# A change to a kernel

A Trainium2 kernel in raw Bass. Each change is traced through the code before it is run; then its result is given, and at the end why.

## The inputs

From the reference program:

~~~python
kernel_name = 'mk_macaron_d2_jaxref_r8_3f34ee'
~~~

The reference program's inputs, by name, type and shape:

~~~text
L0_attn_X: float32 [8, 256, 128]
L0_attn_Wq: float32 [128, 1024]
L0_attn_Wk: float32 [128, 256]
L0_attn_Wv: float32 [128, 256]
L0_attn_Wo: float32 [1024, 128]
L0_ffn_Wg: float32 [128, 8]
L0_ffn_bg: float32 [8]
L0_ffn_W0: float32 [8, 128, 512]
L0_ffn_b0: float32 [8, 512]
L0_ffn_W1: float32 [8, 128, 512]
L0_ffn_b1: float32 [8, 512]
L0_ffn_W2: float32 [8, 512, 128]
L0_ffn_b2: float32 [8, 128]
L1_attn_w: float32 [128]
L1_attn_u: float32 [128]
L1_attn_rk: float32 [128]
L1_attn_rv: float32 [128]
L1_attn_rr: float32 [128]
L1_attn_crk: float32 [128]
L1_attn_crr: float32 [128]
L1_attn_Wk: float32 [128, 128]
L1_attn_Wv: float32 [128, 128]
L1_attn_Wr: float32 [128, 128]
L1_attn_Wck: float32 [512, 128]
L1_attn_Wcv: float32 [128, 512]
L1_attn_Wcr: float32 [128, 128]
L1_attn_ln1_g: float32 [128]
L1_attn_ln1_b: float32 [128]
L1_attn_ln2_g: float32 [128]
L1_attn_ln2_b: float32 [128]
L1_ffn_W1: float32 [8, 128, 512]
L1_ffn_b1: float32 [8, 512]
L1_ffn_W2: float32 [8, 512, 128]
L1_ffn_b2: float32 [8, 128]
L1_ffn_gate_W: float32 [128, 8]
L1_ffn_shared_W: float32 [128, 128]
L1_ffn_shared_b: float32 [128]
L1_ffn_gamma: float32 [128]
L1_ffn_beta: float32 [128]
~~~

## The kernel

This version passes the check below. Parts that the changes do not touch are left out, as marked.

~~~python
import concourse.bass as bass
from concourse import mybir
from contextlib import ExitStack
F32 = mybir.dt.float32
R32 = mybir.dt.float32r
U32 = mybir.dt.uint32
I32 = mybir.dt.int32
ALU = mybir.AluOpType
ACT = mybir.ActivationFunctionType
AX = mybir.AxisListType
P = 128
B, T, D = 8, 256, 128
NT = B * T // P
NBLK = 4
TPB = NT // NBLK
BC = TPB * P
E = 8
HC = 4
EPS = 1e-5
TS = P
NTILE = (2 * NT * P + E * (TS - 1)) // TS
NA = -(-NTILE // 2) * 2
SLOTS_BASE = 2 * NT * P
WSLOTS, XSLOTS, PIECES, LAG = 5, 6, 4, 3
BEHIND = 3
GLU_COLS = 3 * 512 + 2 * HC + 1
MLP_COLS = 2 * 512 + HC + 1
HD, KVH = 64, 4
QW, SINK, WK = 29, 4, 60
QB = -(-T // QW)
KEYS = SINK + WK
ROWS = 4 * QW
# ... lines 33 to 39 stand in the diff
MASKED = -3.0e38
TINY = 1.1754943508222875e-38
KW, VW, RW, CKW, CRW, CVW, RWKV_COLS = 0, 128, 256, 384, 896, 1024, 1536
C_W, C_U, C_RK, C_RV, C_RR, C_CRK, C_CRR, C_G1, C_B1, C_G2, C_B2, N_COLS = range(12)
NEG_INF = -1e38
class Moe:
    def __init__(self, name, gated):
# ... lines 47 to 57 left out
def signals_of_one_use(kind, what):
    if kind in ("glu", "mlp"):
        per = {"_up": HC * NTILE, "_act": HC * NTILE, "_hid": HC * NTILE, "_dn": HC * NTILE, "_gT": NTILE, "_xt": NTILE,
               "_ysb": NTILE, "_yT": NTILE, "_yo": NTILE, "_xn_out": 16 * NBLK, "_logits": 1, "_scattered": 16 * NTILE, "_incl": 1, "_offs": 1,
               "_te": 1, "_onehot": PIECES, "_table": 1, "_idx": 1, "_gap": 1, "_tanh": 1}
        for i in range(WSLOTS):
            per[f"_w_in{i}"] = 16 * turns_of(WSLOTS, i)
        for i in range(XSLOTS):
            per[f"_xg_in{i}"] = 16 * turns_of(XSLOTS, i)
        for b in range(NBLK):
            per[f"_y_in0{b}"] = per[f"_y_in1{b}"] = 16
        return per.get(what, NBLK)
    return NBLK
OF_ONE_KIND = ("_act", "_shared", "_shared_act", "_out_var", "_out_rstd")
class Stage:
    def __init__(self, kind, use, moe_use):
        self.kind, self.use, self.moe_use = kind, use, moe_use
    def shared(self, what):
        return self.kind in ("glu", "mlp") and what not in OF_ONE_KIND
    def __add__(self, what):
        return ("moe" if self.shared(what) else self.kind) + what
    def at(self, what, value):
        return value + (self.moe_use if self.shared(what) else self.use) * signals_of_one_use(self.kind, what)
def later(value):
    return not isinstance(value, int) or value > 0
def build_program(nc, x_in, glu_pack, glu_gate, glu_gate_b, mlp_pack, mlp_gate, mlp_shared, mlp_rows,
                  attn_pack, rwkv_pack, rwkv_cols, out, stages=("glu", "attn", "glu", "mlp", "rwkv", "mlp")):
    ctx = ExitStack()
    with ctx:
        def sb(name, shape, dt=F32):
            return ctx.enter_context(nc.sbuf_tensor(name, shape, dt))
        sems = {}
        def sem(name):
            if name not in sems:
                sems[name] = ctx.enter_context(nc.semaphore(name))
            return sems[name]
        x_tok = sb("x_tok", [P, NT, D])
        ident = sb("ident", [P, P])
        one = sb("one", [P, 1])
        neghalf = sb("neghalf", [P, TPB])
        stats = sb("stats", [P, 2, TPB, 6])
        meanvar = sb("meanvar", [P, 2, TPB, 2])
        var_eps = sb("var_eps", [P, 2, TPB])
# ... lines 101 to 106 stand in the diff
        TR = TRS[0]
        YD = [banks[4][:, 0:TS], banks[5][:, 0:TS]]
        XT, YO = banks[6][:, 0:TS], banks[7][:, 0:TS]
        OFFS, TOTS, TABLE = banks[4][:, 0:E], banks[4][:, E:2 * E], banks[4][:, 64:64 + NA]
        tri = sb("tri", [P, P])
        ones_sq = sb("ones_sq", [P, P])
# ... lines 113 to 147 left out
        mask = sb("mask", [P, 3, KEYS], R32)
        ident_r = sb("ident_r", [P, P], R32)
        wo_raw = sb("wo_raw", [P, ATTN_COLS - OCOL])
        ah = sb("attn_hi", [P, OCOL], R32)
        al = sb("attn_lo", [P, OCOL], R32)
        row_at = sb("row_at", [P, 2])
        key_at = sb("key_at", [P, KEYS])
        seen = sb("seen", [P, 3, KEYS])
        def shared_place(*tensors):
            with ExitStack() as place:
                return [place.enter_context(nc.sbuf_tensor(n, s, d)) for n, s, d in tensors]
        xm_tok, xT_sb, wt, eq_a, oh_a, oh_b, xg, xt, act_ring, hid, yt, yo, y_in, sh_tok = shared_place(
            ("xm_tok", [P, NT, D], F32), ("xT_sb", [P, NBLK, BC], F32), ("weights", [P, WSLOTS, GLU_COLS], F32),
            ("eq_a", [P, 2 * NT, NA], F32), ("oh_a", [P, 2 * NT, NA], R32), ("oh_b", [P, 2 * NT, P], R32),
# ... lines 162 to 178 stand in the diff
            ("mix_f", [P, 1024], F32), ("mix_hi", [P, 2, 1024], R32), ("mix_lo", [P, 2, 1024], R32),
            ("cv_hi", [P, 512], R32), ("cv_lo", [P, 512], R32),
            ("xs_hi", [P, B, T + 1], R32), ("xs_lo", [P, B, T + 1], R32), ("xin", [P, NT, D], F32),
            ("xf", [P, 2, T], F32), ("kf", [P, B, T], F32), ("vf", [P, B, T], F32), ("sr", [P, B, T], F32),
            ("mm", [P, 2, T + 1], F32), ("pp", [P, 2, T + 1], F32), ("aa", [P, 2, T + 1], F32),
            ("t1", [P, 2, T], F32), ("t2", [P, 2, T], F32), ("ss", [P, 2, T], F32), ("gap_kp", [P, B, T], F32),
            ("q_mix", [P, 2, T], F32), ("zf", [P, B, T], F32), ("relu", [P, 2, BC], F32), ("kc", [P, 2, BC], F32),
            ("kc_hi", [P, 2, BC], R32), ("kc_lo", [P, 2, BC], R32), ("sig_c", [P, BC], F32), ("out_c", [P, BC], F32))
        y_mix = kf
        order = [(Stage(kind, stages[:n].count(kind), sum(k in ("glu", "mlp") for k in stages[:n])), kind)
                 for n, kind in enumerate(stages)]
# ... lines 190 to 199 left out
        def rstd_pool(pool, st, name, n, slot=0):
# ... lines 201 to 203 left out
        def three(pe, dst, w_h, w_l, v_h, v_l, start=True, stop=True):
            nc.tensor.matmul(dst, w_h, v_h, start=start, stop=False)
            nc.tensor.matmul(dst, w_h, v_l, start=False, stop=False)
            return nc.tensor.matmul(dst, w_l, v_h, start=False, stop=stop)
        def moments(v, st, name, src, slot=0):
            for t in range(TPB):
                ins = nc.vector.bn_stats(stats[:, slot, t, :], src(t))
# ... lines 211 to 216 left out
        def normalise(v, st, name, src, n, slot=0, dst=None):
            v.wait_ge(sem(st + name + "_rstd"), st.at(name + "_rstd", n + 1))
            dst = dst or (lambda t: xn_tok[:, slot, t, :])
            for t in range(TPB):
                ins = nc.vector.tensor_scalar(dst(t), src(t), meanvar[:, slot, t, 0:1], rstd[:, slot, t:t + 1],
                                              ALU.subtract, ALU.mult)
            return ins
        def layernorm(v, st, name, src, n, dst=None):
            moments(v, st, name, src)
            return normalise(v, st, name, src, n, 0, dst)
        def tile_weights(sp, n, st, m, j):
            slot = j % WSLOTS
            pack = glu_pack if m.gated else mlp_pack
            if j >= WSLOTS:
                sp.wait_ge(sem(st + "_ysb"), st.at("_ysb", j - WSLOTS + 1))
            e = sp.value_load(te_i[0:1, j:j + 1], min_val=0, max_val=E - 1)
            sp.dma_start(wt[:, slot, 0:m.cols], pack[:, bass.ds(e * m.cols, m.cols)]).then_inc(
                sem(st + f"_w_in{slot}"), 16)
        def moe_sp(sp, n, st, m):
            for b in range(NBLK):
                sp.wait_ge(sem(st + "_in_norm"), st.at("_in_norm", b + 1))
                sp.dma_start(xn_dram.ap().rearrange("(t p) d -> p t d", p=P)[:, TPB * b:TPB * (b + 1), :],
                             xm_tok[:, TPB * b:TPB * (b + 1), :]).then_inc(sem(st + "_xn_out"), 16)
            sp.wait_ge(sem(st + "_te"), st.at("_te", 1))
            for j in range(NTILE):
                tile_weights(sp, n, st, m, j)
# ... lines 243 to 248 stand in the diff
                    sp.dma_start(y_in[:, k, TPB * b:TPB * (b + 1), :], src[:, k, :, :]).then_inc(
                        sem(st + f"_y_in{k}{b}"), 16)
        def gather(pool, n, st, m, j):
            slot = j % XSLOTS
            if j >= XSLOTS:
                pool.wait_ge(sem(st + "_gT"), st.at("_gT", j - XSLOTS + 1))
            pool.indirect_dma_start(
                out=xg[:, slot, :], out_offset=None, in_=xn_dram.ap()[:, :],
                in_offset=bass.IndirectOffsetOnAxis(ap=gidx[:, j:j + 1], axis=0)).then_inc(
                sem(st + f"_xg_in{slot}"), 16)
        def scatter(pool, n, st, m, j):
            pool.wait_ge(sem(st + "_yo"), st.at("_yo", j + 1))
            pool.indirect_dma_start(
                out=y_dram.ap()[:, :], out_offset=bass.IndirectOffsetOnAxis(ap=sidx[:, j:j + 1], axis=0),
                in_=yo[:, j, :], in_offset=None, bounds_check=SLOTS_BASE - 1, oob_is_err=False).then_inc(
                sem(st + "_scattered"), 16)
        def attn_weights(pool):
            pool.wait_ge(sem("attn_in"), 16)
            for c in range(OCOL // 512):
                cols = slice(c * 512, (c + 1) * 512)
                pool.tensor_tensor(ah[:, cols], attn_raw[:, cols], one[:, :].broadcast_to([P, 512]),
                                   ALU.mult).then_inc(sem("attn_w_ready"), 1)
                pool.wait_ge(sem("attn_w_ready"), 2 * c + 1)
                pool.tensor_tensor(al[:, cols], attn_raw[:, cols], ah[:, cols].bitcast(F32),
                                   ALU.subtract).then_inc(sem("attn_w_ready"), 1)
# ... lines 274 to 292 left out
        def moe_act(act, n, st, m):
            def enter(b):
                act.wait_ge(sem(st + "_xT"), st.at("_xT", b + 1))
                act.activation(xT_sb[:, b, :], TRS[b % 2][:, :], ACT.Copy).then_inc(sem(st + "_xT_sb"), 1)
# ... lines 297 to 300 left out
            if not m.gated:
                for b in range(NBLK):
                    act.wait_ge(sem(st + "_shared"), st.at("_shared", b + 1))
                    act.activation(sh_tok[:, TPB * b:TPB * (b + 1), :],
                                   banks[b][:, :].rearrange("p (t d) -> p t d", d=D), ACT.Gelu).then_inc(
                        sem(st + "_shared_act"), 1)
            def tile_in(j):
# ... lines 308 to 310 left out
                act.activation(xt[:, j % 2, :], XT, ACT.Copy).then_inc(sem(st + "_xt"), 1)
# ... lines 312 to 431 left out
        def moe_dve(v, n, st, m):
# ... lines 433 to 456 left out
            for k in range(2):
                link(nc.vector.tensor_reduce(top[:, k, :], logits[:, :, :].rearrange(flip), AX.X, ALU.max))
                if k:
                    nc.vector.tensor_tensor(gap[:, :], top[:, 0, :], top[:, 1, :], ALU.subtract).then_inc(
# ... lines 461 to 495 left out
            per = 2 * NT // PIECES
            for i in range(PIECES):
# ... lines 498 to 503 left out
                nc.vector.tensor_tensor(oh_a[:, us, :], eq_a[:, us, :], code[:, us].unsqueeze(2).broadcast_to(hi),
                                        ALU.mult).then_inc(sem(st + "_onehot"), 1)
# ... lines 506 to 512 left out
            if not m.gated:
                for b in range(NBLK):
                    tb = slice(TPB * b, TPB * (b + 1))
                    v.wait_ge(sem(st + "_shared_act"), st.at("_shared_act", b + 1))
                    nc.vector.tensor_scalar_mul(sh_tok[:, tb, :], sh_tok[:, tb, :], 0.5)
                    link(nc.vector.tensor_tensor(x_tok[:, tb, :], x_tok[:, tb, :],
                                                 half_beta[:, :].unsqueeze(1).broadcast_to([P, TPB, D]), ALU.add))
            def chunk(j, c):
# ... lines 521 to 526 left out
                nc.vector.scalar_tensor_tensor(
                    hid[:, k % 4, :], banks[k % 4][:, TS:2 * TS],
                    wt[:, j % WSLOTS, m.bias_lin + c:m.bias_lin + c + 1],
                    act_ring[:, k % 4, :], ALU.add, ALU.mult).then_inc(sem(st + "_hid"), 1)
# ... lines 531 to 540 left out
            def mixed(b):
                v.wait_ge(sem(st + f"_y_in0{b}"), st.at(f"_y_in0{b}", 16))
                v.wait_ge(sem(st + f"_y_in1{b}"), st.at(f"_y_in1{b}", 16))
                for k in range(2):
                    for t in range(TPB * b, TPB * (b + 1)):
                        onto = x_tok if m.gated else sh_tok
                        ins = nc.vector.scalar_tensor_tensor(onto[:, t, :], y_in[:, k, t, :], w_tok[:, k, t:t + 1],
                                                             onto[:, t, :], ALU.mult, ALU.add)
# ... lines 549 to 558 left out
            def out_norm(b):
                tb = slice(TPB * b, TPB * (b + 1))
# ... lines 561 to 563 left out
                link(nc.vector.tensor_tensor(sh_tok[:, tb, :], sh_tok[:, tb, :],
                                             half_gamma[:, :].unsqueeze(1).broadcast_to(spread), ALU.mult))
                nc.vector.tensor_tensor(x_tok[:, tb, :], x_tok[:, tb, :], sh_tok[:, tb, :], ALU.add).then_inc(
                    x_done(n), 1)
            out_moments(0)
            for b in range(NBLK):
                if b + 1 < NBLK:
# ... lines 571 to 578 stand in the diff
            whole, rest = divmod(number, NI)
# ... lines 580 to 620 stand in the diff
                    if q == 0 and i + 1 < NBLK:
# ... lines 622 to 635 stand in the diff
                if kind == "K":
                    return
                act.wait_ge(sem(st + "_proj"), st.at("_proj", number + 1))
                bank = banks[5 + number % 2]
                if kind == "Q":
                    own = q_sb[:, i % 2, :, j // 4, j % 4, :].rearrange("p (s q) w -> p s q w", s=2)
                    tok = bank[:, :].rearrange("p (s t) -> p s t", s=2)
                    whole, rest = (QB - 1) * QW, T - (QB - 1) * QW
                    act.activation(own[:, :, 0:QB - 1, :], tok[:, :, 0:whole].rearrange("p s (q w) -> p s q w", w=QW),
# ... lines 645 to 655 stand in the diff
                if u >= 4:
                    act.wait_ge(sem(st + "_probsT"), st.at("_probsT", u - 3))
                act.activation(probs[0:ROWS, u % 4, :, :], scores[0:ROWS, u % 2, :, :], ACT.Exp).then_inc(
                    sem(st + "_exp"), 1)
            def turned(u):
                act.wait_ge(sem(st + "_probsT"), st.at("_probsT", u + 1))
                if u >= 2:
                    act.wait_ge(sem(st + "_y"), st.at("_y", u - 1))
                act.activation(probsT[:, u % 2, :], banks[2 + u % 2][:, 0:4 * ROWS], ACT.Copy).then_inc(
                    sem(st + "_probsT_read"), 1)
            def mixed(u):
                i, q = u // QB, u % QB
                act.wait_ge(sem(st + "_y"), st.at("_y", u + 1))
                if q == 0 and i:
                    act.wait_ge(sem(st + "_wo_T"), st.at("_wo_T", i))
                act.activation(y_sb[:, :, :, q * QW:(q + 1) * QW].rearrange("p s j w -> p (s j) w"),
                               banks[4][:, 0:4 * ROWS].rearrange("p (g w) -> p g w", w=QW), ACT.Copy).then_inc(
                    sem(st + "_y_read"), 1)
            def leave(i):
                act.wait_ge(sem(st + "_wo_T"), st.at("_wo_T", i + 1))
                act.activation(wo_T[:, :], banks[7][:, :], ACT.Copy).then_inc(sem(st + "_wo_T_read"), 1)
            act.wait_ge(sem(st + "_pad"), st.at("_pad", PADS))
            enter(0)
            for item in ITEMS:
                project(0, item)
            for i in range(NBLK):
                for q in range(QB):
                    u = QB * i + q
# ... lines 684 to 686 left out
                    for item in slot[0:1]:
                        project(i + 1, item)
                    exponent(u)
                    for item in slot[1:]:
                        project(i + 1, item)
# ... lines 692 to 703 left out
        def attn_pe(pe, n, st, m):
            def enter(i):
                pe.wait_ge(sem(st + "_in_norm"), st.at("_in_norm", i + 1))
                if i:
                    pe.wait_ge(sem(st + "_xl"), st.at("_xl", i))
                if i >= 3:
                    pe.wait_ge(x_done(n), x_at(n, i - 2))
                for t in range(TPB):
                    ins = nc.tensor.transpose(banks[7][:, t * P:(t + 1) * P], xn_tok[:, i % 2, t, :], ident[:, :])
                ins.then_inc(sem(st + "_xT"), 1)
            def project(i, item):
                number = NI * i + ITEMS.index(item)
                kind, j = item[0], int(item[1])
                if number >= 2:
# ... lines 718 to 741 stand in the diff
                if u >= 2:
# ... lines 743 to 749 stand in the diff
                for s in range(2):
                    for p2 in range(2):
                        at = s * 256 + p2 * P
                        ins = nc.tensor.matmul(bank[0:ROWS, at:at + P],
                                               q_sb[:, i % 2, QB * s + q, p2, :, :].rearrange("p r w -> p (r w)"),
                                               k_sb[:, i % 2, QB * s + q, p2, :, :].rearrange("p h k -> p (h k)"),
                                               start=False, stop=s == 1 and p2 == 1)
                ins.then_inc(sem(st + "_scores"), 1)
            def turn(u):
                pe.wait_ge(sem(st + "_probs"), st.at("_probs", u + 1))
                if u >= 2:
                    pe.wait_ge(sem(st + "_probsT_read"), st.at("_probsT_read", u - 1))
                for g in range(4):
                    ins = nc.tensor.transpose(banks[2 + u % 2][:, g * ROWS:(g + 1) * ROWS],
                                              probs[0:ROWS, u % 4, 2 * g:2 * g + 2, :].rearrange("p h k -> p (h k)"),
                                              ident[0:ROWS, 0:ROWS])
# ... lines 766 to 771 stand in the diff
                for s in range(2):
                    for p2 in range(2):
                        g = 2 * s + p2
                        ins = nc.tensor.matmul(banks[4][:, g * ROWS:(g + 1) * ROWS], v_sb[:, i % 2, s, q, p2, :],
                                               probsT[:, u % 2, g * ROWS:(g + 1) * ROWS], start=True, stop=True)
                ins.then_inc(sem(st + "_y"), 1)
            def leave(i):
                pe.wait_ge(sem(st + "_y_read"), st.at("_y_read", QB * (i + 1)))
                pe.wait_ge(sem(st + "_xl"), st.at("_xl", min(i + 3, NBLK)))
                if i:
                    pe.wait_ge(x_done(n), x_at(n, i))
                for j in range(8):
                    ins = nc.tensor.matmul(banks[7][:, :], wo_raw[:, j * P:(j + 1) * P],
                                           y_sb[:, :, j, 0:T], start=j == 0, stop=j == 7)
                ins.then_inc(sem(st + "_wo_T"), 1)
                pe.wait_ge(sem(st + "_wo_T_read"), st.at("_wo_T_read", i + 1))
                for t in range(TPB):
                    ins = nc.tensor.transpose(banks[7][:, t * P:(t + 1) * P], wo_T[:, t * P:(t + 1) * P], ident[:, :])
# ... lines 790 to 796 left out
            for item in ITEMS:
                project(0, item)
            for i in range(NBLK):
                for q in range(QB):
                    u = QB * i + q
# ... lines 802 to 804 left out
                    if i + 1 < NBLK:
                        for item in attn_items(i)[q]:
                            project(i + 1, item)
# ... lines 808 to 819 left out
        def attn_dve(v, n, st, m):
            def enter(i):
                v.wait_ge(x_done(n - 1), x_at(n - 1, i + 1))
                if i >= 2:
                    v.wait_ge(sem(st + "_xT"), st.at("_xT", i - 1))
                moments(v, st, "_in", lambda t: x_tok[:, TPB * i + t, :])
                normalise(v, st, "_in", lambda t: x_tok[:, TPB * i + t, :], i, 0,
# ... lines 827 to 847 stand in the diff
                sc = banks[u % 2][0:ROWS, :].rearrange("p (h k) -> p h k", k=KEYS)
                link(nc.vector.tensor_reduce(rowmax[0:ROWS, u % 2, :], sc, AX.X, ALU.max))
                if u >= 2:
                    v.wait_ge(sem(st + "_exp"), st.at("_exp", u - 1))
                nc.vector.tensor_tensor(scores[0:ROWS, u % 2, :, :], sc,
                                        rowmax[0:ROWS, u % 2, :].unsqueeze(2).broadcast_to(wide),
                                        ALU.subtract).then_inc(sem(st + "_centred"), 1)
            def sums(u):
                v.wait_ge(sem(st + "_exp"), st.at("_exp", u + 1))
                link(nc.vector.tensor_reduce(rowsum[0:ROWS, u % 2, :], probs[0:ROWS, u % 4, :, :], AX.X, ALU.add))
                link(nc.vector.tensor_scalar_max(rowsum[0:ROWS, u % 2, :], rowsum[0:ROWS, u % 2, :], TINY))
                if u >= 4:
                    v.wait_ge(sem(st + "_probs"), st.at("_probs", u - 3))
                nc.vector.reciprocal(rowinv[0:ROWS, u % 4, :], rowsum[0:ROWS, u % 2, :]).then_inc(sem(st + "_rowinv"), 1)
            def leave(i):
                v.wait_ge(sem(st + "_wo"), st.at("_wo", i + 1))
                xb = x_tok[:, TPB * i:TPB * (i + 1), :]
# ... lines 865 to 874 stand in the diff
                    centre(u)
                    if q == 0 and i + 1 < NBLK:
                        enter(i + 1)
                    if q == 1 and i + 1 < NBLK:
# ... lines 879 to 887 stand in the diff
            leave(NBLK - 1)
        def rwkv_sp(sp, n, st, m):
            if n:
                sp.wait_ge(x_done(n - 1), x_at(n - 1, NBLK))
            sp.dma_start(mix_raw[:, :], rwkv_pack).then_inc(sem(st + "_raw_in"), 16)
            sp.dma_start(mix_cols[:, :], rwkv_cols).then_inc(sem(st + "_raw_in"), 16)
        def rwkv_pool(pool, n, st, m):
            if n:
                pool.wait_ge(x_done(n - 1), x_at(n - 1, NBLK))
            zero = [(xs_h[:, :, 0:1].bitcast(F32), 0.0), (xs_l[:, :, 0:1].bitcast(F32), 0.0), (mm[:, :, 0:1], NEG_INF),
                    (pp[:, :, 0:1], NEG_INF), (aa[:, :, 0:1], 0.0)]
            for k, (x, value) in enumerate(zero):
                pool.memset(x, value).then_inc(sem(st + "_pad"), 1)
                pool.wait_ge(sem(st + "_pad"), st.at("_pad", k + 1))
# ... lines 902 to 909 left out
        def seqs(b):
            return slice(2 * b, 2 * b + 2)
        def two(ap):
            return ap.rearrange("p (s t) -> p s t", s=2)
        def rwkv_act(act, n, st, m):
            act.wait_ge(sem(st + "_raw_in"), st.at("_raw_in", 32))
            def affine_hi(bank, g, name, count):
                act.wait_ge(sem(st + name + "T"), st.at(name + "T", count + 1))
                if count:
                    act.wait_ge(sem(st + name + "_lo"), st.at(name + "_lo", count))
                act.activation(xf[:, :, :], two(bank[:, :]), ACT.Identity, scale=mix_cols[:, g:g + 1],
                               bias=mix_cols[:, g + 1:g + 2]).then_inc(sem(st + name + "_f"), 1)
                act.wait_ge(sem(st + name + "_f"), st.at(name + "_f", count + 1))
                act.activation(xs_h[:, seqs(count), 1:T + 1], xf[:, :, :], ACT.Copy).then_inc(
                    sem(st + name + "_hi"), 1)
            for b in range(NBLK):
                affine_hi(TR, C_G1, "_xa", b)
                for j, (dst, f) in enumerate(((kf, ACT.Copy), (vf, ACT.Copy), (sr, ACT.Sigmoid))):
                    act.wait_ge(sem(st + "_kvr"), st.at("_kvr", 3 * b + j + 1))
                    act.activation(dst[:, seqs(b), :], two(banks[j][:, :]), f).then_inc(sem(st + "_kvr_read"), 1)
# ... lines 930 to 943 left out
            def head(b):
                affine_hi(banks[7], C_G2, "_xb", b)
            def body(b):
# ... lines 947 to 949 left out
                act.activation(sig_c[:, :], banks[2][:, :], ACT.Sigmoid).then_inc(sem(st + "_sig_c"), 1)
                for c in range(HC):
# ... lines 952 to 955 left out
                    act.activation(relu[:, k % 2, :], banks[k % 2][:, :], ACT.Relu).then_inc(sem(st + "_relu"), 1)
# ... lines 957 to 959 left out
                    act.activation(kc_h[:, k % 2, :], kc[:, k % 2, :], ACT.Copy).then_inc(sem(st + "_kc_hi"), 1)
# ... lines 961 to 965 left out
        def rwkv_pe(pe, n, st, m):
# ... lines 967 to 977 left out
            pe.wait_ge(sem(st + "_pad"), st.at("_pad", 5))
            for b in range(NBLK):
# ... lines 980 to 986 left out
                for j, c in enumerate((KW, VW, RW)):
                    if later(3 * (b - 1) + j + 1):
                        pe.wait_ge(sem(st + "_kvr_read"), st.at("_kvr_read", 3 * (b - 1) + j + 1))
                    shifted(banks[j][:, :], slice(c, c + P), b).then_inc(sem(st + "_kvr"), 1)
            def head(b):
# ... lines 992 to 1002 left out
                transposes(banks[7], lambda t: xn_tok[:, 0, t, :]).then_inc(sem(st + "_xbT"), 1)
            def body(b):
# ... lines 1005 to 1009 left out
                shifted(banks[2][:, :], slice(CRW, CRW + P), b).then_inc(sem(st + "_cr"), 1)
                def up(c):
# ... lines 1012 to 1014 left out
                    shifted(banks[k % 2][:, :], slice(CKW + c * P, CKW + (c + 1) * P), b).then_inc(sem(st + "_ck"), 1)
# ... lines 1016 to 1040 left out
        def rwkv_dve(v, n, st, m):
# ... lines 1042 to 1055 left out
            nc.vector.tensor_tensor(cv_l[:, :], mix_raw[:, CVW:RWKV_COLS], cv_h[:, :].bitcast(F32),
                                    ALU.subtract).then_inc(sem(st + "_w_ready"), 1)
            def rest(name, b):
                v.wait_ge(sem(st + name + "_hi"), st.at(name + "_hi", b + 1))
                nc.vector.tensor_tensor(xs_l[:, seqs(b), 1:T + 1], xf[:, :, :], xs_h[:, seqs(b), 1:T + 1].bitcast(F32),
                                        ALU.subtract).then_inc(sem(st + name + "_lo"), 1)
# ... lines 1062 to 1070 left out
            v.wait_ge(sem(st + "_pad"), st.at("_pad", 5))
            for b in range(NBLK):
# ... lines 1073 to 1099 left out
                nc.vector.tensor_tensor(vv, vv, aa[:, :, 0:T], ALU.subtract).then_inc(sem(st + "_va"), 1)
            for b in range(NBLK):
                y, z = y_mix[:, seqs(b), :], zf[:, seqs(b), :]
                v.wait_ge(sem(st + "_q"), st.at("_q", b + 1))
                link(nc.vector.tensor_tensor(z, q_mix[:, :, :], vf[:, seqs(b), :], ALU.mult))
                link(nc.vector.tensor_tensor(z, z, y, ALU.add))
                nc.vector.tensor_tensor(z, z, sr[:, seqs(b), :], ALU.mult).then_inc(sem(st + "_z"), 1)
# ... lines 1107 to 1118 left out
            def body(b):
                for c in range(HC):
# ... lines 1121 to 1124 left out
                    nc.vector.tensor_tensor(kc[:, k % 2, :], relu[:, k % 2, :], relu[:, k % 2, :], ALU.mult).then_inc(
                        sem(st + "_kc"), 1)
                    v.wait_ge(sem(st + "_kc_hi"), st.at("_kc_hi", k + 1))
                    nc.vector.tensor_tensor(kc_l[:, k % 2, :], kc[:, k % 2, :], kc_h[:, k % 2, :].bitcast(F32),
                                            ALU.subtract).then_inc(sem(st + "_kc_lo"), 1)
# ... lines 1130 to 1133 left out
                nc.vector.tensor_tensor(out_c[:, :], banks[4 + b % 2][:, :], sig_c[:, :], ALU.mult).then_inc(
# ... lines 1135 to 1151 left out
        def _(sp):
            for b in range(NBLK):
                sp.dma_start(x_tok[:, TPB * b:TPB * (b + 1), :],
                             x_in.rearrange("b (t p) d -> p (b t) d", p=P)[:, TPB * b:TPB * (b + 1), :]).then_inc(
                    sem("x_loaded"), 16)
            sp.dma_start(gate_raw["glu"][:, :], glu_gate).then_inc(sem("small_in"), 16)
            sp.dma_start(gate_raw["mlp"][:, :], mlp_gate).then_inc(sem("small_in"), 16)
            sp.dma_start(shared_raw[:, :], mlp_shared).then_inc(sem("small_in"), 16)
            sp.dma_start(gate_bias[:, :], glu_gate_b.broadcast_to([P, E])).then_inc(sem("small_in"), 16)
            sp.dma_start(half_gamma[:, :], mlp_rows[0:1, :].broadcast_to([P, D])).then_inc(sem("small_in"), 16)
# ... lines 1162 to 1167 stand in the diff
            for n, (st, kind) in enumerate(order):
                parts[kind][1](sp, n, st, parts[kind][0])
            for b in range(NBLK):
                sp.wait_ge(x_done(len(order) - 1), x_at(len(order) - 1, b + 1))
                sp.dma_start(out.rearrange("b (t p) d -> p (b t) d", p=P)[:, TPB * b:TPB * (b + 1), :],
                             x_tok[:, TPB * b:TPB * (b + 1), :]).then_inc(sem("stored"), 16)
            sp.wait_ge(sem("stored"), 16 * NBLK)
        @block.gpsimd
        def _(pool):
            pool.memset(ident[:, :], 0.0).then_inc(sem("ident_zero"), 1)
            pool.memset(one[:, :], 1.0)
# ... lines 1179 to 1197 left out
            pool.iota(key_at[:, :], pattern=[[1, KEYS]], base=-SINK, channel_multiplier=0,
# ... lines 1199 to 1203 left out
            for n, (st, kind) in enumerate(order):
                parts[kind][2](pool, n, st, parts[kind][0])
        @block.scalar
        def _(act):
            for n, (st, kind) in enumerate(order):
                parts[kind][3](act, n, st, parts[kind][0])
        @block.tensor
        def _(pe):
            pe.wait_ge(sem("ident_set"), 1)
            for n, (st, kind) in enumerate(order):
# ... lines 1214 to 1219 stand in the diff
            v.wait_ge(sem("tables_set"), 8)
            v.wait_ge(sem("ident_set"), 1)
            nc.vector.tensor_copy(ident_r[:, :], ident[:, :])
            for r in range(1, 4):
                link(nc.vector.tensor_scalar(row_at[:, 1:2], row_at[:, 0:1], float(QW), float(-QW),
                                             ALU.is_ge, ALU.mult))
                link(nc.vector.tensor_tensor(row_at[:, 0:1], row_at[:, 0:1], row_at[:, 1:2], ALU.add))
            nc.vector.tensor_scalar(seen[:, 0, :], key_at[:, :], row_at[:, 0:1], None, ALU.is_ge)
            link(nc.vector.tensor_scalar_add(row_at[:, 1:2], row_at[:, 0:1], float(LEFT)))
            link(nc.vector.tensor_scalar(seen[:, 1, :], key_at[:, :], row_at[:, 1:2], None, ALU.is_le))
            link(nc.vector.tensor_tensor(seen[:, 2, :], seen[:, 0, :], seen[:, 1, :], ALU.mult))
            for q in range(2):
                link(nc.vector.tensor_scalar(seen[:, q, :], key_at[:, :], float(SINK + LEFT - QW * q), None, ALU.is_ge))
                link(nc.vector.tensor_tensor(seen[:, q, :], seen[:, q, :], seen[:, 2, :], ALU.mult))
            nc.vector.memset(seen[:, 1:3, 0:SINK], 1.0)
            link(nc.vector.tensor_scalar_add(row_at[:, 1:2], row_at[:, 0:1], -float(SINK)))
            link(nc.vector.tensor_scalar(seen[:, 0, 0:SINK], key_at[:, 0:SINK], row_at[:, 1:2], None, ALU.is_le))
            nc.vector.tensor_scalar(mask[:, :, :], seen[:, :, :], -1.0, -HIDDEN, ALU.add, ALU.mult).then_inc(
# ... lines 1238 to 1241 left out
            for n, (st, kind) in enumerate(order):
                parts[kind][5](v, n, st, parts[kind][0])
def _layout(i):
# ... lines 1245 to 1247 left out
    def col(v):
        return v.reshape(-1, 128).T
    def pack(ups, down, biases):
        per = []
        for e in range(E):
            down_e = down[e].reshape(HC, 128, 128).transpose(1, 0, 2).reshape(128, 512)
            per.append(np.concatenate([u[e] for u in ups] + [down_e] + [col(b[e]) for b in biases], axis=1))
        return np.ascontiguousarray(np.concatenate(per, axis=1))
# ... lines 1256 to 1258 left out
    wq = a("L0_attn_Wq").reshape(D, 2, 2, 4, HD).transpose(0, 1, 3, 2, 4).reshape(D, 1024)
    wo = a("L0_attn_Wo").reshape(2, 2, 4, HD, D).transpose(1, 3, 0, 2, 4).reshape(D, 1024)
    attn = np.concatenate([wq, a("L0_attn_Wk"), a("L0_attn_Wv"), wo], axis=1)
    cv = a("L1_attn_Wcv").T.reshape(HC, 128, 128).transpose(1, 0, 2).reshape(128, 512)
    rwkv = np.concatenate([a("L1_attn_Wk").T, a("L1_attn_Wv").T, a("L1_attn_Wr").T, a("L1_attn_Wck").T,
                           a("L1_attn_Wcr").T, cv], axis=1)
    cols = np.stack([a("L1_attn_" + n) for n in ("w", "u", "rk", "rv", "rr", "crk", "crr", "ln1_g", "ln1_b", "ln2_g",
                                                 "ln2_b")], axis=1)
    rows = np.stack([a("L1_ffn_gamma"), a("L1_ffn_beta")])
    return {
        "x_in": a("L0_attn_X"), "glu_pack": glu, "glu_gate": a("L0_ffn_Wg"), "glu_gate_b": a("L0_ffn_bg")[None, :],
        "mlp_pack": mlp, "mlp_gate": a("L1_ffn_gate_W"), "mlp_shared": shared, "mlp_rows": rows,
# ... lines 1271 to 1282 left out
~~~

## The check

Each version is built for the chip and then run in the instruction-level simulator with its race detector on. The run must end, and the outputs must be finite and agree with the reference within bounds. A version can fail by a data race, a semaphore race, a deadlock, NaN or inf, wrong values, a read of memory that it has not written, or a refusal by the build. The simulator fills memory that was never written with NaN and refuses most reads of bytes that still belong to an earlier tile.

## Change 1, to the kernel above

~~~diff
--- before.py
+++ after.py
@@ -33,7 +33,7 @@
 LEFT = WK - QW
 XAW = LEFT + QB * QW
 QPAD = QB * QW
-PADS = 16
+PADS = 8
 HIDDEN = -(2.0 ** 126)
 ATTN_COLS = 1024 + 256 + 256 + 1024
 QCOL, KCOL, VCOL, OCOL = 0, 1024, 1280, 1536
@@ -101,6 +101,7 @@
         rstd = sb("rstd", [P, 2, TPB])
         xn_tok = sb("xn_tok", [P, 2, TPB, D])
         xn_dram = nc.dram_tensor("xn_rows", [NT * P, D], F32)
+        v_rows = nc.dram_tensor("v_rows", [2 * NBLK * 2 * XAW, 256], F32)
         y_dram = nc.dram_tensor("y_rows", [2 * NT * P, D], F32)
         banks = [ctx.enter_context(nc.psum_tensor(f"bank{i}", [P, 512], F32)) for i in range(8)]
         TRS = banks[6:8]
@@ -162,17 +163,18 @@
             ("xg", [P, XSLOTS, D], F32), ("xt", [P, 2, TS], F32), ("act_ring", [P, 4, TS], F32),
             ("hid", [P, 4, TS], F32), ("yt", [P, 2, TS], F32), ("yo", [P, NTILE, D], F32),
             ("y_in", [P, 2, NT, D], F32), ("sh_tok", [P, NT, D], F32))
-        xa_h, xa_l, win_h, win_l, q_sb, k_sb, v_sb, y_sb, scores, probs, probsT, rowmax, rowsum, rowinv, wo_T = shared_place(
-            ("xa_hi", [P, 2, XAW], R32), ("xa_lo", [P, 2, XAW], R32),
-            ("win_hi", [P, 2, QB, 2, KEYS], R32), ("win_lo", [P, 2, QB, 2, KEYS], R32),
+        xa_h, xa_l, kd, vd, q_sb, k_sb, v_sb, y_sb, scores, probs, probsT, rowmax, rowsum, rowinv, wo_T = shared_place(
+            ("xa_hi", [P, BC], R32), ("xa_lo", [P, BC], R32),
+            ("kd", [P, 2, 2, XAW], F32), ("vd", [P, 2, TPB, 2, 2, HD], F32),
             ("q_sb", [P, 2, 2 * QB, 2, 4, QW], F32), ("k_sb", [P, 2, 2 * QB, 2, 2, KEYS], F32),
             ("v_sb", [P, 2, 2, QB, 2, P], F32), ("y_sb", [P, 2, 8, QPAD], F32),
             ("scores", [P, 2, 8, KEYS], F32), ("probs", [P, 4, 8, KEYS], F32), ("probsT", [P, 2, 4 * ROWS], F32),
             ("rowmax", [P, 2, 8], F32), ("rowsum", [P, 2, 8], F32), ("rowinv", [P, 4, 8], F32), ("wo_T", [P, BC], F32))
+        zero_rows = y_in[:, 1, 0:2, :].rearrange("p t d -> p (t d)")
         attn_raw = y_in[:, 0, :, :].rearrange("p t d -> p (t d)")[:, 0:OCOL]
-        def overlapped(x, s):
-            first = x[:, s, 0:WK]
-            return bass.AP(first.tensor, first.offset, [list(first.ap[0]), [QW, QB], [1, WK]])
+        def overlapped(x):
+            first = x[:, :, 0:WK]
+            return bass.AP(first.tensor, first.offset, [list(first.ap[0]), list(first.ap[1]), [QW, QB], [1, WK]])
         (mix_raw, mix_cols, one_minus, mix_f, mix_h, mix_l, cv_h, cv_l, xs_h, xs_l, xin, xf, kf, vf, sr, mm, pp, aa,
          t1, t2, ss, gap_kp, q_mix, zf, relu, kc, kc_h, kc_l, sig_c, out_c) = shared_place(
             ("mix_raw", [P, RWKV_COLS], F32), ("mix_cols", [P, N_COLS], F32), ("one_minus", [P, 5], F32),
@@ -243,6 +245,7 @@
             sp.wait_ge(sem(st + "_scattered"), st.at("_scattered", 16 * NTILE))
             if n == 0:
                 sp.wait_ge(sem("attn_w_ready"), 2 * OCOL // 512)
+                sp.wait_ge(sem("v_zero"), 16 * 4)
             for b in range(NBLK):
                 src = y_dram.ap().rearrange("(k t p) d -> p k t d", k=2, p=P)[:, :, TPB * b:TPB * (b + 1), :]
                 for k in range(2):
@@ -571,8 +574,7 @@
                     out_moments(b + 1)
                 out_norm(b)
         def attn_items(i):
-            return ((), (), ("Q0", "Q1"), ("Q2", "Q3"), ("Q4", "K0", "V0"), ("Q5", "K1", "V1", "V2"),
-                    ("Q6", "K2", "V3", "V4"), ("Q7", "K3", "V5", "V6"), ("K4", "K5", "V7", "V8"))
+            return ((), (), ("V0", "V1"), ("K0", "K1"), ("Q0", "Q1"), ("Q2", "Q3"), ("Q4", "Q5"), ("Q6",), ("Q7",))
         ITEMS = [x for slot in attn_items(0) for x in slot]
         NI = len(ITEMS)
         def evacuated(number, by_dve):
@@ -580,41 +582,49 @@
             mine = [x[0] == "K" if by_dve else x[0] != "K" for x in ITEMS]
             return whole * sum(mine) + sum(mine[:rest])
         PAIRS = NBLK * QB
+        VG = 3
+        def v_windows(i, s, h, first, count, width, step):
+            at = ((h * NBLK + i) * 2 + s) * XAW + first
+            return bass.AP(v_rows, at * 256, [[256, width], [step * 256, count], [1, 256]])
         def attn_sp(sp, n, st, m):
-            pass
+            sp.wait_ge(sem("v_zero"), 16 * 4)
+            for i in range(NBLK):
+                sp.wait_ge(sem(st + "_proj_act"), evacuated(NI * i + 2, False))
+                for s in range(2):
+                    for h in range(2):
+                        at = ((h * NBLK + i) * 2 + s) * XAW + LEFT
+                        sp.dma_start(bass.AP(v_rows, at * 256, [[256, P], [P * 256, 2], [1, 256]]),
+                                     vd[:, h, 2 * s:2 * s + 2, :, :, :].rearrange("p t a h d -> p t (a h d)")).then_inc(
+                            sem(st + "_v_out"), 16)
+                sp.wait_ge(sem(st + "_v_out"), st.at("_v_out", 64 * (i + 1)))
+                if i >= 2:
+                    sp.wait_ge(sem(st + "_y"), st.at("_y", QB * (i - 1)))
+                for s in range(2):
+                    for h in range(2):
+                        sp.dma_start(v_sb[HD * h:HD * h + SINK, i % 2, s, :, :, :].rearrange("p q a c -> p q (a c)"),
+                                     v_windows(i, s, h, LEFT, QB, SINK, 0)).then_inc(sem(st + "_v_in0"), 16)
+                for g in range(QB // VG):
+                    for s in range(2):
+                        for h in range(2):
+                            sp.dma_start(
+                                v_sb[HD * h + SINK:HD * h + HD, i % 2, s, VG * g:VG * g + VG, :, :].rearrange(
+                                    "p q a c -> p q (a c)"),
+                                v_windows(i, s, h, QW * VG * g, VG, WK, QW)).then_inc(sem(st + f"_v_in{g}"), 16)
         def attn_pool(pool, n, st, m):
             if n:
                 pool.wait_ge(x_done(n - 1), x_at(n - 1, NBLK))
-            zero = [xa_h[:, :, 0:LEFT].bitcast(F32), xa_l[:, :, 0:LEFT].bitcast(F32),
-                    xa_h[:, :, LEFT + T:XAW].bitcast(F32), xa_l[:, :, LEFT + T:XAW].bitcast(F32),
-                    q_sb[:, :, QB - 1, :, :, T - QW * (QB - 1):QW], q_sb[:, :, 2 * QB - 1, :, :, T - QW * (QB - 1):QW], k_sb[HD:2 * HD, :, :, :, 0, :], k_sb[0:HD, :, :, :, 1, :],
-                    v_sb[HD:2 * HD, :, :, :, :, 0:HD], v_sb[0:HD, :, :, :, :, HD:2 * HD]]
-            done = 0
-            for x in zero:
-                for part in ([x] if len(x.shape) == 3 else [x[:, 0], x[:, 1]]):
-                    pool.memset(part, 0.0).then_inc(sem(st + "_pad"), 1)
-                    done += 1
-                    pool.wait_ge(sem(st + "_pad"), done)
             rstd_pool(pool, st, "_in", 0)
-            def windows(i, side):
-                w, x = ((win_h, xa_h), (win_l, xa_l))[side]
-                pool.wait_ge(sem(st + "_xl"), st.at("_xl", i + 1))
-                if i:
-                    pool.wait_ge(sem(st + "_proj"), st.at("_proj", NI * i))
-                for s in range(2):
-                    for at, k, src in ((0, SINK, x[:, s, LEFT:LEFT + SINK].unsqueeze(1).broadcast_to([P, QB, SINK])),
-                                       (SINK, WK, overlapped(x, s))):
-                        both = [P, QB, 2, k]
-                        pool.tensor_tensor(w[:, s, :, :, at:at + k], src.bitcast(F32).unsqueeze(2).broadcast_to(both),
-                                           one[:, :].unsqueeze(2).unsqueeze(3).broadcast_to(both), ALU.mult).then_inc(
-                            sem(st + "_win"), 1)
+            last = T - QW * (QB - 1)
+            for x in (kd[:, :, :, 0:LEFT], kd[:, :, :, LEFT + T:XAW], vd[:, 0, :, :, 1, :], vd[:, 1, :, :, 0, :],
+                      q_sb[:, 0, QB - 1, :, :, last:QW], q_sb[:, 1, QB - 1, :, :, last:QW],
+                      q_sb[:, 0, 2 * QB - 1, :, :, last:QW], q_sb[:, 1, 2 * QB - 1, :, :, last:QW]):
+                pool.memset(x, 0.0).then_inc(sem(st + "_pad"), 1)
+            pool.wait_ge(sem(st + "_pad"), PADS)
             def normal(u):
                 pool.wait_ge(sem(st + "_rowinv"), st.at("_rowinv", u + 1))
                 pr = probs[0:ROWS, u % 4, :, :]
                 pool.tensor_tensor(pr, pr, rowinv[0:ROWS, u % 4, :].unsqueeze(2).broadcast_to([ROWS, 8, KEYS]),
                                    ALU.mult).then_inc(sem(st + "_probs"), 1)
-            windows(0, 0)
-            windows(0, 1)
             for i in range(NBLK):
                 for q in range(QB):
                     u = QB * i + q
@@ -622,14 +632,13 @@
                         rstd_pool(pool, st, "_in", i + 1)
                     if u:
                         normal(u - 1)
-                    if q in (1, 2) and i + 1 < NBLK:
-                        windows(i + 1, q - 1)
             normal(PAIRS - 1)
         def attn_act(act, n, st, m):
             def enter(i):
                 act.wait_ge(sem(st + "_xT"), st.at("_xT", i + 1))
-                act.activation(xa_h[:, :, LEFT:LEFT + T], banks[7][:, :].rearrange("p (s t) -> p s t", s=2),
-                               ACT.Copy).then_inc(sem(st + "_xh"), 1)
+                if i:
+                    act.wait_ge(sem(st + "_proj"), st.at("_proj", NI * i))
+                act.activation(xa_h[:, :], banks[7][:, :], ACT.Copy).then_inc(sem(st + "_xh"), 1)
             def project(i, item):
                 number = NI * i + ITEMS.index(item)
                 kind, j = item[0], int(item[1])
@@ -645,11 +654,11 @@
                                    ACT.Copy, scale=HD ** -0.5)
                     ins = act.activation(own[:, :, QB - 1, 0:rest], tok[:, :, whole:T], ACT.Copy, scale=HD ** -0.5)
                 else:
-                    view = bank[:, :].rearrange("p (s a h d) -> p s a h d", s=2, a=2, h=2)
+                    view = bank[:, :].rearrange("p (t a h d) -> p t a h d", t=2, a=2, h=2)
+                    if i:
+                        act.wait_ge(sem(st + "_v_out"), st.at("_v_out", 64 * i))
                     for h in range(2):
-                        rows = slice(HD * h, HD * h + HD)
-                        ins = act.activation(v_sb[rows, i % 2, :, j, :, HD * h:HD * h + HD], view[rows, :, :, h, :],
-                                             ACT.Copy)
+                        ins = act.activation(vd[:, h, 2 * j:2 * j + 2, :, h, :], view[:, :, :, h, :], ACT.Copy)
                 ins.then_inc(sem(st + "_proj_act"), 1)
             def exponent(u):
                 act.wait_ge(sem(st + "_centred"), st.at("_centred", u + 1))
@@ -718,24 +727,17 @@
                     by_dve = ITEMS[(number - 2) % NI][0] == "K"
                     pe.wait_ge(sem(st + ("_proj_dve" if by_dve else "_proj_act")), evacuated(number - 1, by_dve))
                 bank = banks[5 + number % 2]
-                if item == "Q0":
+                if item == ITEMS[0]:
                     pe.wait_ge(sem(st + "_xl"), st.at("_xl", i + 1))
-                if item == "K0":
-                    pe.wait_ge(sem(st + "_win"), st.at("_win", 8 * i + 8))
-                if kind == "Q":
-                    c = slice(QCOL + j * P, QCOL + (j + 1) * P)
-                    ins = three(pe, bank[:, :], ah[:, c], al[:, c], xa_h[:, :, LEFT:LEFT + T], xa_l[:, :, LEFT:LEFT + T])
-                elif kind == "K":
-                    p2, third = j // 3, j % 3
-                    c = slice(KCOL + p2 * P, KCOL + (p2 + 1) * P)
-                    k = slice(6 * third, 6 * third + 6)
-                    wh, wl = (w[:, :, :, 0, :].rearrange("p s q k -> p (s q) k")[:, k, :] for w in (win_h, win_l))
-                    ins = three(pe, bank[:, 0:6 * KEYS], ah[:, c], al[:, c], wh, wl)
+                if kind == "V":
+                    c = slice(VCOL, VCOL + KVH * HD)
+                    for t in range(2):
+                        tok = slice((2 * j + t) * P, (2 * j + t + 1) * P)
+                        ins = three(pe, bank[:, t * 256:(t + 1) * 256], xa_h[:, tok], xa_l[:, tok], ah[:, c], al[:, c])
                 else:
-                    c = slice(VCOL, VCOL + KVH * HD)
-                    for s in range(2):
-                        wh, wl = (w[:, s, j, :, :].rearrange("p a k -> p (a k)") for w in (win_h, win_l))
-                        ins = three(pe, bank[:, s * 256:(s + 1) * 256], wh, wl, ah[:, c], al[:, c])
+                    first = (QCOL if kind == "Q" else KCOL) + j * P
+                    c = slice(first, first + P)
+                    ins = three(pe, bank[:, :], ah[:, c], al[:, c], xa_h[:, :], xa_l[:, :])
                 ins.then_inc(sem(st + "_proj"), 1)
             def score(u):
                 i, q = u // QB, u % QB
@@ -743,7 +745,7 @@
                     pe.wait_ge(sem(st + "_centred"), st.at("_centred", u - 1))
                 if q == 0:
                     pe.wait_ge(sem(st + "_proj_act"), evacuated(NI * (i + 1), False))
-                    pe.wait_ge(sem(st + "_proj_dve"), evacuated(NI * (i + 1), True))
+                    pe.wait_ge(sem(st + "_win"), st.at("_win", 2 * (i + 1)))
                 bank = banks[u % 2]
                 nc.tensor.matmul(bank[:, :], ident_r[:, :], mask[:, min(q, 2), :].unsqueeze(1).broadcast_to([P, 8, KEYS]),
                                  start=True, stop=False)
@@ -766,6 +768,9 @@
                 ins.then_inc(sem(st + "_probsT"), 1)
             def mix(u):
                 i, q = u // QB, u % QB
+                if q % VG == 0:
+                    per = 128 if q == 0 else 64
+                    pe.wait_ge(sem(st + f"_v_in{q // VG}"), st.at(f"_v_in{q // VG}", per * (i + 1)))
                 pe.wait_ge(sem(st + "_probsT_read"), st.at("_probsT_read", u + 1))
                 if u:
                     pe.wait_ge(sem(st + "_y_read"), st.at("_y_read", u))
@@ -827,21 +832,31 @@
                           lambda t: xn_tok[:, i % 2, t, :]).then_inc(sem(st + "_in_norm"), 1)
             def low(i):
                 v.wait_ge(sem(st + "_xh"), st.at("_xh", i + 1))
-                nc.vector.tensor_tensor(xa_l[:, :, LEFT:LEFT + T], banks[7][:, :].rearrange("p (s t) -> p s t", s=2),
-                                        xa_h[:, :, LEFT:LEFT + T].bitcast(F32), ALU.subtract).then_inc(
+                nc.vector.tensor_tensor(xa_l[:, :], banks[7][:, :], xa_h[:, :].bitcast(F32), ALU.subtract).then_inc(
                     sem(st + "_xl"), 1)
             def project(i, item):
                 number = NI * i + ITEMS.index(item)
                 kind, j = item[0], int(item[1])
                 if kind != "K":
                     return
-                p2, third = j // 3, j % 3
                 v.wait_ge(sem(st + "_proj"), st.at("_proj", number + 1))
-                view = banks[5 + number % 2][:, 0:6 * KEYS].rearrange("p (g k) -> p g k", k=KEYS)
+                nc.vector.tensor_copy(kd[:, j, :, LEFT:LEFT + T],
+                                      banks[5 + number % 2][:, :].rearrange("p (s t) -> p s t", s=2)).then_inc(
+                    sem(st + "_proj_dve"), 1)
+            def key_windows(i, p2):
+                v.wait_ge(sem(st + "_proj_dve"), 2 * i + p2 + 1)
+                if i < 2:
+                    v.wait_ge(sem(st + "_k_pad"), 2 * i + 2)
                 for h in range(2):
                     rows = slice(HD * h, HD * h + HD)
-                    ins = nc.vector.tensor_copy(k_sb[rows, i % 2, 6 * third:6 * third + 6, p2, h, :], view[rows, :, :])
-                ins.then_inc(sem(st + "_proj_dve"), 1)
+                    own = k_sb[rows, i % 2, :, p2, h, :].rearrange("p (s q) k -> p s q k", s=2)
+                    dense = kd[rows, p2, :, :]
+                    nc.vector.tensor_copy(own[:, :, :, 0:SINK],
+                                          dense[:, :, LEFT:LEFT + SINK].unsqueeze(2).broadcast_to([HD, 2, QB, SINK]))
+                    ins = nc.vector.tensor_copy(own[:, :, :, SINK:KEYS], overlapped(dense))
+                ins.then_inc(sem(st + "_win"), 1)
+            def clear_keys(par, h):
+                nc.vector.memset(k_sb[HD * (1 - h):HD * (2 - h), par, :, :, h, :], 0.0).then_inc(sem(st + "_k_pad"), 1)
             wide = [ROWS, 8, KEYS]
             def centre(u):
                 v.wait_ge(sem(st + "_scores"), st.at("_scores", u + 1))
@@ -865,10 +880,14 @@
                 nc.vector.tensor_tensor(xb, xb, banks[7][:, :].rearrange("p (t d) -> p t d", d=D),
                                         ALU.add).then_inc(x_done(n), 1)
             enter(0)
+            clear_keys(0, 0)
             low(0)
+            clear_keys(0, 1)
             v.wait_ge(sem(st + "_pad"), st.at("_pad", PADS))
-            for item in ITEMS:
-                project(0, item)
+            project(0, "K0")
+            project(0, "K1")
+            key_windows(0, 0)
+            key_windows(0, 1)
             for i in range(NBLK):
                 for q in range(QB):
                     u = QB * i + q
@@ -879,9 +898,13 @@
                         low(i + 1)
                     if u:
                         sums(u - 1)
+                    if i == 0 and q in (1, 2):
+                        clear_keys(1, q - 1)
                     if i + 1 < NBLK:
                         for item in attn_items(i)[q]:
                             project(i + 1, item)
+                        if q in (4, 5):
+                            key_windows(i + 1, q - 4)
                     if q == 3 and i:
                         leave(i - 1)
             sums(PAIRS - 1)
@@ -1162,6 +1185,13 @@
             sp.dma_start(half_beta[:, :], mlp_rows[1:2, :].broadcast_to([P, D])).then_inc(sem("small_in"), 16)
             sp.dma_start(wo_raw[:, :], attn_pack[:, OCOL:ATTN_COLS]).then_inc(sem("wo_in"), 16)
             sp.dma_start(attn_raw, attn_pack[:, 0:OCOL]).then_inc(sem("attn_in"), 16)
+            sp.wait_ge(sem("zero_rows_set"), 1)
+            for h in range(2):
+                for first, count in ((0, LEFT), (LEFT + T, XAW - LEFT - T)):
+                    each = 2 * NBLK
+                    sp.dma_start(bass.AP(v_rows, (h * each * XAW + first) * 256, [[256, count], [XAW * 256, each], [1, 256]]),
+                                 zero_rows[0:count, :].unsqueeze(1).broadcast_to([count, each, 256])).then_inc(
+                        sem("v_zero"), 16)
             for t in range(TPB):
                 sp.dma_start(shared_row[0:1, t * D:(t + 1) * D], mlp_shared[:, D:D + 1].rearrange("d o -> o d"),
                              allow_slow_non_contiguous=True).then_inc(sem("small_in"), 16)
@@ -1214,6 +1244,7 @@
                 parts[kind][4](pe, n, st, parts[kind][0])
         @block.vector
         def _(v):
+            nc.vector.memset(zero_rows, 0.0).then_inc(sem("zero_rows_set"), 1)
             link(nc.vector.memset(not_first[:, :, :], 1.0))
             nc.vector.memset(not_first[:, :, 0:1], 0.0)
             v.wait_ge(sem("small_in"), 16 * 10)
~~~

### Trace

1. Inventory, in diff order.
- `PADS` becomes 8, and DRAM `v_rows` is new, with 2*4*2*292 = 4672 rows of 256.
- `win_*` goes. `xa_h/xa_l` become [P,512], `kd` and `vd` are new, and `zero_rows` is a view of `y_in`. `overlapped` keeps a second dim.
- `moe_sp` at n == 0 adds a wait on `v_zero`.
- `attn_items` has 12 items, so NI = 12: V0 V1 K0 K1 Q0..Q7.
- `attn_sp` now stores `vd` to `v_rows` (`_v_out`) and loads windows into `v_sb` (`_v_in0..2`).
- Pool drops `windows` and issues eight memsets.
- ACT `enter` waits on `_proj`, and V items write `vd`.
- PE projections use `xa_*` directly. `score` waits on `_win`, and `mix` waits on `_v_in{g}`.
- DVE gets dense K copies, `key_windows` and `clear_keys`.
- At startup there are four `v_zero` DMAs and one DVE memset.

2. Constants: QW=29, QB=9, LEFT=31, XAW=292, KEYS=64. Is every row of `v_rows` written before it is read? Zero DMAs cover rows 0..30 and 287..291 of each of 16 groups, and `_v_out` covers 31..286. The last window starts at 29*8=232 and ends at 292. `sp.wait_ge(sem("v_zero"), 16 * 4)` matches 2*2 DMAs. Coverage is complete.

3. `zero_rows` is `y_in[:,1,0:2,:]`, [P,256], beside `attn_raw` in k=0. DVE memsets it first, and SP waits on `zero_rows_set`. The first `y_in` DMA comes after the `v_zero` wait. The DVE memset precedes its `small_in` wait, so the inserted SP wait makes no cycle.

4. V layout. V item j fills tiles 2j and 2j+1, which is sequence s=j. `vd[:, h, ..., h, :]` gets head h, and the memsets zero the other half. A 256-column row is (a h d), which equals (a c) of `v_sb`. Partitions 64h..64h+3 take sinks and 64h+4..64h+63 take windows. The values match the old block form.

5. `vd` has one copy. ACT waits for `_v_out` at 64*i before writing block i, and four DMAs of 16 give 64 per block. SP raises `_v_out` beyond 64*i only after `_proj_act` 10i+2, which follows that ACT wait. This semaphore has no ambiguity. The memset halves are ordered by ACT's `_pad` wait at 8, then `_proj_act`.

6. `xa_h` has one copy. ACT `enter(i)` waits for `_proj` NI*i, so all reads of block i-1 are over. `low(i)` follows `_xh`, which covers `xa_l`. `item == ITEMS[0]` waits for `_xl` i+1 before V0 reads either half.

7. PSUM: NI is even, so V0 uses bank 5, V1 bank 6, K0 bank 5, K1 bank 6. K0 is number 2 and waits for `_proj_act` evacuated(1)=1. Q0 is number 4 and waits for `_proj_dve` evacuated(3)=1. V's second `start=True` comes after the first 256-column group is closed, so the Trainium skill's PSUM page rule on clearing `has_written` bits costs nothing.

8. Keys. `key_windows(i,p2)` waits for `_proj_dve` 2i+p2+1, so the dense copy has landed. `_k_pad` reaches 2 before block 0 and 4 at q=2, before `key_windows(1,0)` at q=4. The overlapped AP is [row],[292,2],[29,9],[1,60], ending at 292. PE waits for `_win` 2(i+1). The slot being rewritten was last read by scores of block i-1, which DVE already awaited in `centre`.

9. Can `clear_keys(0,0)` run while MoE buffers live? DVE gets there after its own `mixed(3)`, which waits for `_y_in`. Those loads follow `_scattered`, hence all tiles. Ordered.

10. `v_sb` reuse: for i>=2 SP waits for `_y` QB*(i-1), so all mixes of block i-2 are done. For deadlock, SP's `_y` wait concerns only blocks two back, and ACT's `_v_out` wait concerns a store needing only earlier V items. No cycle appears.

11. Now `_v_in{g}`. Per block, `_v_in0` gets 64 from sinks plus 64 from windows, and `_v_in1` and `_v_in2` get 64. The waits are `per * (i + 1)`. Totals match, but can block 1's increments meet block 0's wait? SP never waits on any `_v_in`. In trip i=1 it needs `_proj_act` >= evacuated(14, False) = 12, then `_v_out` >= 128. The `if i >= 2` guard skips `_y`. It then issues block 1's loads on the same three semaphores.

12. Does `_proj_act` 12 imply that PE passed block 0's waits? ACT does V0 and V1 of block 1 in slot u=2. `mix(3)` needs `_probsT_read` 4, hence `exponent(3)`, which ACT issues in slot 3, after that V1. `mix(6)`, the waiter on `_v_in2`, needs slot 6. So both waits come after the event that frees SP, whatever the omitted PE lag is. `_v_in0` depends on omitted lines, but the other two do not.

13. Does a queue order block 0's loads before block 1's? Trip 1 waits for `_v_out`, a different set of DMAs. The Trainium skill's DMA page says completion is not FIFO per issuing engine, and warns that two DMAs in flight sharing one semaphore can satisfy a wait with mixed increments. To the check, `_v_in1 >= 64` can therefore be met by part of block 0's 64 plus part of block 1's 64. Nothing closes this.

14. A later trip: i=2 waits for `_y` 9 and `_proj_act` 22. ACT's V1 of block 2 comes in slot u=11, while `mix(12)` holds the `_v_in1 >= 128` wait. Block 2's increments are again unordered with it. At i=3, `_y` 18 covers blocks 0 and 1, but `mix(21)` of block 2 is equally open.

15. Weighing: values, layout, slots, banks and waits for cycles all close. The remaining fault is in the `_v_in1` and `_v_in2` semaphores, shared by consecutive blocks with no acknowledgement back to SP. The forecast is a semaphore race, with some doubt whether the detector flags it if the simulated loads finish well apart.

Verdict before the run: it fails with a semaphore race (chance of passing: 24 in 100).

### Result

The version failed with a semaphore race.

~~~text
SemaphoreRace: SP (I-702) increments semaphore 127:attn_v_in0 from 128 to 144 and is not ordered after PE (I-8821)'s wait for it >= 128, which can be met by SP (I-680) (incremented it to 16), SP (I-681) (incremented it to 32), SP (I-682) (incremented it to 48), SP (I-683) (incremented it to 64), SP (I-684) (incremented it to 80), SP (I-685) (incremented it to 96), SP (I-686) (incremented it to 112), SP (I-687) (incremented it to 128) and also by SP (I-681) (incremented it to 32), SP (I-682) (incremented it to 48), SP (I-683) (incremented it to 64), SP (I-684) (incremented it to 80), SP (I-685) (incremented it to 96), SP (I-686) (incremented it to 112), SP (I-687) (incremented it to 128) and this update: on hardware the wait may pass after either.
~~~

## Trying a fix

Step 13 found the fault. I-680 to I-687 are block 0's eight `_v_in0` loads, I-702 is block 1's first, and I-8821 is the wait of `mix(0)`. SP needs PE's acknowledgement before each group; `_y` already provides it, for all three semaphores.

~~~diff
--- before.py
+++ after.py
@@ -598,6 +598,6 @@
                             sem(st + "_v_out"), 16)
                 sp.wait_ge(sem(st + "_v_out"), st.at("_v_out", 64 * (i + 1)))
-                if i >= 2:
-                    sp.wait_ge(sem(st + "_y"), st.at("_y", QB * (i - 1)))
+                if i:
+                    sp.wait_ge(sem(st + "_y"), st.at("_y", QB * (i - 1) + 1))
                 for s in range(2):
                     for h in range(2):
@@ -605,4 +605,6 @@
                                      v_windows(i, s, h, LEFT, QB, SINK, 0)).then_inc(sem(st + "_v_in0"), 16)
                 for g in range(QB // VG):
+                    if i and g:
+                        sp.wait_ge(sem(st + "_y"), st.at("_y", QB * (i - 1) + VG * g + 1))
                     for s in range(2):
                         for h in range(2):
~~~

Block i's group g now starts after the previous block's mix at q = 3g, whose `_v_in{g}` wait comes before its `_y` signal. The first wait also covers the old slot guard. Each mix depends only on loads gated nine mixes earlier, and the stores precede those loads, so no cycle appears. The waits need no new semaphore. A second fault in the key windows, padding or numerics could still be hidden. Chance of passing: 77 in 100.

The patched version passed the check.

The run confirms that the `_y` waits end the message and that no cycle arises; it was not run on a chip. The patch cures the fault by ordering each group's loads after the previous block's wait. It gives up loading ahead of those mixes. For the window loads, the forecast's "Each mix depends only on loads gated nine mixes earlier" holds at q = 3g; the other mixes are ten or eleven later. Its "SP needs PE's acknowledgement before each group" is too strict: a wait on SP for the previous block's full `_v_in{g}` count, before that group's next loads, would also meet the rule (not run). The wait before g = 0 and those before g = 1 and 2 were not tested apart.

## Why change 1 failed

The rule that decides the case is the check's: where a wait counts DMA increments, an increment that it did not count must be ordered after the wait, or after the increments that it counted. Across DMAs spread over engines, issue order gives neither.

Before the change no DMA filled `v_sb`. ACT wrote it and PE waited for `_proj_act`, whose increments come in ACT's own order.

The Trainium skill's DMA page says completion is not FIFO per issuing engine, and that two in-flight DMAs on one semaphore can fill each other's count.

The trace in hindsight. The forecast was right. Steps 11 and 13 decided it. Recounts agree: evacuated(14, False) = 12, evacuated(26, False) = 22, and 64 + 64 = 128 for `_v_in0`.

Step 15 is too narrow: "The remaining fault is in the `_v_in1` and `_v_in2` semaphores". All three are affected, and the patched version orders all three.

Step 12 left `_v_in0` open because PE's and ACT's slot order is partly left out; the result closes that. It also settles step 15's doubt whether the detector would object.

Step 10's `_y` wait protected the slots, from block 2 on, but left the shared counts open between consecutive blocks. Step 8 mislabels one block: the slot that `key_windows(i, p2)` rewrites was last read by the scores of block i-2, not i-1. The in-loop call is `key_windows(i + 1, q - 4)`, so DVE has awaited those scores and the step's conclusion stands.

To carry over. When double-buffered DMA loads signal a semaphore shared by consecutive blocks, check that the issuer is ordered after the consumer's previous wait on that semaphore, or after all the increments that this wait counted. A guard such as `if i >= 2` protects the two slots but leaves a single shared count open between consecutive blocks.
